# A change to a kernel

A Trainium2 kernel in raw Bass. Each change is traced through the code before it is run; then its result is given, and at the end why.

## The inputs

From the reference program:

~~~python
kernel_name = 'mk_gnn_preln_d1_gnn_r8_425aab'
_drawn_inputs = setup_inputs
def setup_inputs(seed: int=0):
    np.random.seed(seed)
    _w = jnp.asarray
    def _rec_inputs():
        import jax
        import jax.numpy as jnp
        _gk = jax.random.key(seed)
        x = -0.000202 + 1 * jax.random.normal(jax.random.fold_in(_gk, 1), (12500, 128), jnp.float32)
        _s = jax.random.randint(jax.random.fold_in(_gk, 2), (100000,), 0, 12500, jnp.int32)
        _d = jax.random.randint(jax.random.fold_in(_gk, 3), (100000,), 0, 12500, jnp.int32)
        _loop = jnp.arange(12500, dtype=jnp.int32)
        src = jnp.concatenate([_s, _d, _loop])
        dst = jnp.concatenate([_d, _s, _loop])
        _o = jnp.argsort(dst, stable=True)
        src = src[_o]
        dst = dst[_o]
        edge_attr_16 = 0.000254156 + 0.999948 * jax.random.normal(jax.random.fold_in(_gk, 11), (212500, 16), jnp.float32)
        return (x, src, dst, edge_attr_16)
    x, src, dst, edge_attr_16 = _rec_inputs()
    def _L0_gnn_setup():
        import jax, jax.numpy as jnp
        import numpy as np
        N, E = (6250, 100000)
        D, ED, L = (128, 16, 3)
        key = jax.random.key(seed)
        ks = jax.random.split(key, 16)
        inp = {'x': jax.random.normal(ks[0], (N, D), jnp.float32), 'edge_index': jax.random.randint(ks[1], (2, E), 0, N, jnp.int64), 'edge_attr': jax.random.normal(ks[2], (E, ED), jnp.float32), 'enc_w': jax.random.normal(ks[3], (D, D), jnp.float32) / np.sqrt(D), 'enc_b': jnp.zeros((D,), jnp.float32), 'edge_w': jax.random.normal(ks[4], (L, ED, D), jnp.float32) / np.sqrt(ED), 'edge_b': jnp.zeros((L, D), jnp.float32), 'mlp_w1': jax.random.normal(ks[5], (L, D, 2 * D), jnp.float32) / np.sqrt(D), 'mlp_b1': jnp.zeros((L, 2 * D), jnp.float32), 'mlp_w2': jax.random.normal(ks[6], (L, 2 * D, D), jnp.float32) / np.sqrt(2 * D), 'mlp_b2': jnp.zeros((L, D), jnp.float32), 'eps': jnp.zeros((L,), jnp.float32), 'out_w': jax.random.normal(ks[7], (D * (L + 1), D), jnp.float32) / np.sqrt(D * (L + 1)), 'out_b': jnp.zeros((D,), jnp.float32)}
        return inp
    _L0_gnn_all = _L0_gnn_setup()
    _L0_gnn_in = {k: v for k, v in _L0_gnn_all.items() if k in ('enc_w', 'enc_b', 'edge_w', 'edge_b', 'mlp_w1', 'mlp_b1', 'mlp_w2', 'mlp_b2', 'eps', 'out_w', 'out_b')}
    del _L0_gnn_all
    return {'x': x, 'src': src, 'dst': dst, 'edge_attr_16': edge_attr_16, 'L0_gnn_enc_w': _L0_gnn_in['enc_w'], 'L0_gnn_enc_b': _L0_gnn_in['enc_b'], 'L0_gnn_edge_w': _L0_gnn_in['edge_w'], 'L0_gnn_edge_b': _L0_gnn_in['edge_b'], 'L0_gnn_mlp_w1': _L0_gnn_in['mlp_w1'], 'L0_gnn_mlp_b1': _L0_gnn_in['mlp_b1'], 'L0_gnn_mlp_w2': _L0_gnn_in['mlp_w2'], 'L0_gnn_mlp_b2': _L0_gnn_in['mlp_b2'], 'L0_gnn_eps': _L0_gnn_in['eps'], 'L0_gnn_out_w': _L0_gnn_in['out_w'], 'L0_gnn_out_b': _L0_gnn_in['out_b']}
def setup_inputs(seed=0):
    import zlib
    import numpy as np
    out = dict(_drawn_inputs(seed))
    spreads = {'L0_gnn_enc_b': (0.0, 0.1),
     'L0_gnn_edge_b': (0.0, 0.1),
     'L0_gnn_mlp_b1': (0.0, 0.1),
     'L0_gnn_mlp_b2': (0.0, 0.1),
     'L0_gnn_eps': (0.0, 0.1),
     'L0_gnn_out_b': (0.0, 0.1)}
    factors = {}
    for name, (base, spread) in spreads.items():
        noise = np.random.default_rng([zlib.crc32(name.encode()), seed]).standard_normal(out[name].shape)
        drawn = base * np.exp(spread * noise) if base else spread * noise
        out[name] = jnp.asarray(drawn.astype(out[name].dtype))
    for name, factor in factors.items():
        out[name] = (out[name] * factor).astype(out[name].dtype)
    return out
~~~

## The kernel

This version passes the check below. Parts that the changes do not touch are left out, as marked.

~~~python
import concourse.bass as bass
from concourse import mybir
from contextlib import ExitStack
P = 128
D = 128
KE = 16
WIN = 64
TG = 4
EP = P
HB = 8
RING = 16
UT = 4
UC = UT * P
XP = 20
FIRST = 8
LAST = 2
EARLY = 64
NE_PS = 4
NA_PS = 2
AHEAD = 8
KEPT = 5
NTERM = 8
BATCH = 4
NHOT = 2 * BATCH
S0 = 32
N0 = 4
def gnn_kernel(nc, x_t, src_t, dst_t, dst_g, ea_t, enc_w, enc_b, edge_w, edge_b, w1, b1, w2, b2,
               eps, out_w, out_b, out, edges, nodes):
    f32, i32 = mybir.dt.float32, mybir.dt.int32
    ALU, ACT, AX = mybir.AluOpType, mybir.ActivationFunctionType, mybir.AxisListType
    NT = x_t.shape[1] // D
    NP = NT * P
    NI = NT // UT
    ND = (-(-nodes // P) - LAST) // UT
    NU = ND + 1
    NR = ND * UT + LAST
    NTR = -(-edges // EP)
    NG = -(-NTR // TG)
    GL = NTR - (NG - 1) * TG
    NFULL = (NG - 1) // RING
    REST = NG - NFULL * RING
    NTE = src_t.shape[1]
    NGP = NTE // TG
    NB = NGP // HB
    NBU = NG // HB
    NQ = NG // BATCH
    L = w1.shape[0]
    assert REST == RING and NG % (2 * BATCH) == 0 and RING == 2 * AHEAD and AHEAD == HB == 2 * BATCH
    HC = w1.shape[2] // D
    GR = 4
    KA = TG * KE + 1
    parts = [0, FIRST] + list(range(XP, NT + 1, XP))
    NPARTS = len(parts) - 1
    assert NT % XP == 0 and FIRST % UT == 0 and FIRST < XP and XP % UT == 0 and HC == 2 and NI > 8
    assert ND * UT + LAST == -(-nodes // P) and NB == -(-NG // HB) and NGP <= P * GR and NI <= NBU
    h_table = [nc.dram_tensor(f"h_table{u}", (NR * P, D), f32).ap() for u in range(2)]
    h_units = [h[0:ND * UC, :].rearrange("(i p j) d -> p i (j d)", p=P, j=UT) for h in h_table]
    h_last = [h[ND * UC:NR * P, :].rearrange("(p j) d -> p (j d)", j=LAST) for h in h_table]
    spans_dram = nc.dram_tensor("spans", (2, NGP), i32).ap()
    ctx = ExitStack()
    with ctx:
        def sb(name, shape, dt=f32):
            return ctx.enter_context(nc.sbuf_tensor(name, shape, dt))
        def sem(name):
            return ctx.enter_context(nc.semaphore(name))
        def sems(name, n):
            return [sem(f"{name}{i}") for i in range(n)]
        out_acc = sb("out_acc", [P, NT, D])
        agg_t = sb("agg_t", [P, NP + WIN])
        rows = sb("rows", [P, RING, TG, D])
        attr = [sb(f"attr{i}", [KA, HB * EP]) for i in range(2)]
        idx = sb("idx", [P, NTE], i32)
        far_idx = sb("far_idx", [P, TG], i32)
        far_attr = sb("far_attr", [KA, EP])
        terms = sb("terms", [P, NTERM, TG, D])
        onehot = sb("onehot", [P, NHOT, TG, WIN])
        dst_rel = sb("dst_rel", [P, NTE])
        lo = sb("lo", [NGP // GR, 2, GR])
        span = sb("span", [NGP // GR, GR])
        spans_i = sb("spans_i", [NGP // GR, 2, GR], i32)
        base_row = sb("base_row", [1, NGP], i32)
        far_row = sb("far_row", [1, NGP], i32)
        span_row = sb("span_row", [1, NGP], i32)
        span_max = sb("span_max", [1, 1], i32)
        later_lo = [sb(f"later_lo{i}", [1, 2 * NB]) for i in range(2)]
        ends_i = sb("ends_i", [1, ND], i32)
        ends = sb("ends", [1, ND])
        block_i = sb("block_i", [1, NB], i32)
        block_f = sb("block_f", [1, NB])
        no_far = sb("no_far", [1, 1])
        upto = sb("upto", [1, NB + 1])
        unit_at = sb("unit_at", [1, NB + 1], i32)
        extra = sb("extra", [1, 1], i32)
        iota = sb("iota", [P, WIN])
# ... lines 95 to 112 left out
        vs = sb("vs", [P, NT])
        std = sb("std", [P, NT])
        rstd = sb("rstd", [P, NT])
        nmr = sb("nmr", [P, NT])
        hid = sb("hid", [P, HC, UC])
        h_t = sb("h_t", [P, UC])
        h_n = sb("h_n", [P, UT, D])
        p_hn = [rows[:, u, :, :] for u in range(4)]
        p_rows = [rows[:, 4 + u, :, :] for u in range(4)]
        encb_row = h_t[KA - 1:KA, 0:D]
        early = rows[:, 8:12, :, :].rearrange("p r t d -> p (r t d)")
        dst_n = early[0:NGP // GR, 0:GR * TG * EP].bitcast(i32).rearrange("c (g e) -> c g e", g=GR)
        below = early[0:1, 0:NB * ND].rearrange("a (b i) -> a b i", i=ND)
        dst_i = rows[:, 12:16, :, :].rearrange("p r t d -> p (r t d)")[0:EP, 0:NTE].bitcast(i32)
        hot_flat = onehot[:, :, :, :].rearrange("p r t w -> p (r t w)")
        base_all = hot_flat[:, 0:NGP].bitcast(i32)
        iota_i = hot_flat[:, NGP + 6 * NT:NGP + 6 * NT + WIN].bitcast(i32)
        stats = hot_flat[:, NGP:NGP + 6 * NT].rearrange("p (t s) -> p t s", s=6)
        bank = [ctx.enter_context(nc.psum_tensor(f"bank{i}", [P, 512], f32)) for i in range(8)]
        e_ps = [bank[i] for i in (0, 1, 2, 5)]
        agg_ps = bank[3:3 + NA_PS]
        iota_ps = [ps[:, BATCH * WIN:(BATCH + 1) * WIN] for ps in agg_ps]
        zh_ps, zt_ps = bank[6], bank[7]
        turn_ps, enc_ps, h_ps = bank[0:2], bank[3:5], bank[6:8]
        o0_ps = bank[6:8]
# ... lines 138 to 149 left out
        s_eps = sem("s_eps")
        s_ready = sem("s_ready")
        s_stats = sem("s_stats")
        s_var = sem("s_var")
# ... lines 154 to 198 left out
        N_PAR = 7
        N_CONST = 10
        block = ctx.enter_context(nc.Block())
        def by_tile(cols, tiles):
            return cols.rearrange("d (p j) -> d j p", j=tiles)
        def take(eng, s, n):
            eng.wait_ge(s, n)
            eng.sem_clear(s)
        def wait_apart(eng, s, n):
            eng.wait_ge(s, n)
            eng.sem_inc(s_passed[eng.engine], 1)
        def part_ahead(i):
            return (i + 7) // (XP // UT) + 1, (i + 7) % (XP // UT)
        def by_act(i):
            part, u = part_ahead(i)
            return u in (1, 2, 3) if part < NPARTS else i % 2 == 1
        def wait_copied(eng, i):
            alike = sum(by_act(j) == by_act(i) for j in range(i + 1))
            eng.wait_ge(p_copied_a if by_act(i) else p_copied_v, alike)
        def load_extra(eng):
            eng.wait_ge(s_ready, 1)
            return eng.value_load(extra[0:1, 0:1], min_val=0, max_val=NP // WIN + 1)
        def far_passes(eng, n, one_pass, after=None, before=None):
            with eng.If(n > 0):
                if before:
                    before()
                with eng.Fori(0, n):
                    one_pass()
                if after:
                    after()
        def load_unit(eng, hb):
            return eng.value_load(unit_at[0:1, bass.ds(hb, 1)], min_val=0, max_val=ND)
        def unit_before(unit):
            return nc.s_assert_within(unit - 1, 0, ND - 1, skip_runtime_bounds_check_because=(
                "the table holds 1 to ND or 0, and 0 is branched around"))
        def real_tiles(body, k):
            return GL if isinstance(body, int) and k == REST - 1 else TG
        def uses_of_slot(slot):
            return NFULL + (slot < REST)
        def uses_of_half(half):
            return NFULL + (REST > half * HB)
        def load_left(eng):
            return eng.value_load(unit_at[0:1, NBU:NBU + 1], min_val=0, max_val=ND)
        def nodes_left(eng, first, node_body, before=None):
            with eng.If(first < ND):
                if before:
                    before()
                with eng.Fori(first, ND) as i:
                    node_body(i)
        def load_x(eng, part):
            t = slice(parts[part], parts[part + 1])
            eng.dma_start(out_acc[:, t, :], x_t[:, t.start * D:t.stop * D].rearrange("p (t d) -> p t d", d=D))\
               .then_inc(s_x[part], 16)
        @block.sync
        def _(sp):
            for i in range(NI):
                wait_copied(sp, i)
                made = p_rows[i % 4].rearrange("p t d -> p (t d)")
                if i < ND:
                    sp.dma_start(h_units[0][:, i, :], made).then_inc(p_stored[i % 4], 16)
                else:
                    sp.dma_start(h_last[0], made[:, 0:LAST * D]).then_inc(p_stored[i % 4], 16)
                if i == 12:
# ... lines 262 to 276 left out
                if i == 16:
                    sp.dma_start(eps1[:, 0:L], eps.partition_broadcast(P)).then_inc(s_par, 16)
                    sp.dma_start(outw[:, :, :], out_w.rearrange("(l k) n -> k l n", k=D)).then_inc(s_par, 16)
                    sp.dma_start(outb[:, :], out_b.partition_broadcast(P)).then_inc(s_par, 16)
            def load_attr(body, half):
                sp.dma_start(attr[half][0:KA - 1, :], ea_t[:, bass.ds((body * 2 + half) * (HB * EP), HB * EP)])\
                  .then_inc(attr_in[half], 16)
            load_attr(0, 0)
            sp.dma_start(dst_n, dst_g.rearrange("c (g e) -> c g e", g=GR)).then_inc(s_dst, 16)
# ... lines 286 to 289 left out
            for l in range(L):
                def far_pass():
                    with sp.Fori(0, NG) as g:
                        take(sp, f_next, 1)
                        sp.dma_start(far_idx[0:EP, :], src_t[:, bass.ds(g * TG, TG)]).then_inc(f_idx, 16)
                        sp.dma_start(far_attr[0:KA - 1, :], ea_t[:, bass.ds(g * EP, EP)]).then_inc(f_attr, 16)
                def store(i):
                    if l < L - 1:
                        sp.wait_ge(rows_ready, i + (l * NU + 1 + N0))
                        sp.dma_start(h_units[(l + 1) % 2][:, bass.ds(i, 1), :],
                                     h_n[:, :, :].rearrange("p t d -> p (t d)").unsqueeze(1)).then_inc(stored, 16)
                    else:
                        sp.wait_ge(o_added, i + (l * NU + 1 + N0))
                        sp.dma_start(out[:, bass.ds(i * (UT * D), UT * D)].rearrange("p (t d) -> p t d", d=D),
                                     out_acc[:, bass.ds(i * UT, UT), :]).then_inc(s_out, 16)
                def store_unit(hb):
                    unit = load_unit(sp, hb)
                    with sp.If(unit > 0):
                        store(unit_before(unit))
                with nc.Fori(1, NFULL + 1, engines=(mybir.EngineType.SP,), hint_back_edge=True) as c:
                    for half in range(2):
                        sp.wait_ge(e_done, c * RING + (l * NG + half * HB + S0 - HB))
                        load_attr(c, half)
                        store_unit(c * 2 + (half - 2))
                for half in range(2):
                    if l < L - 1:
                        sp.wait_ge(e_done, NFULL * RING + l * NG + half * HB + HB + S0)
                        load_attr(0, half)
                    store_unit(NFULL * 2 + half)
                first = load_left(sp)
                far_passes(sp, n_far, far_pass)
                nodes_left(sp, first, store)
                if l < L - 1:
                    sp.wait_ge(rows_ready, ND + l * NU + (1 + N0))
                    sp.dma_start(h_last[(l + 1) % 2], h_n[:, 0:LAST, :].rearrange("p t d -> p (t d)"))\
                      .then_inc(stored, 16)
            sp.wait_ge(o_added, L * NU + N0)
            sp.dma_start(out[:, ND * UT * D:NR * D].rearrange("p (t d) -> p t d", d=D), out_acc[:, ND * UT:NR, :])\
              .then_inc(s_out, 16)
            sp.wait_ge(stored, (L - 1) * NU * 16 + 16)
            sp.wait_ge(s_out, 16 * NU)
        @block.gpsimd
        def _(g):
            g.sem_inc(stored, 16)
            g.memset(ident[:, :], 0.0).then_inc(s_const, 1)
            g.iota(iota_i, pattern=[[1, WIN]], base=0, channel_multiplier=0).then_inc(s_const, 1)
            g.iota(ends_i[:, :], pattern=[[UC, ND]], base=UC, channel_multiplier=0).then_inc(s_const, 1)
            g.iota(block_i[:, :], pattern=[[1, NB]], base=0, channel_multiplier=0).then_inc(s_const, 1)
            g.memset(eps1[:, L:L + 1], 0.0).then_inc(s_const, 1)
            g.memset(lneps[:, :], 1e-5).then_inc(s_const, 1)
            g.memset(agg_t[:, NP:NP + WIN], 0.0).then_inc(s_const, 1)
            for i in range(2):
                g.memset(later_lo[i][:, NB:2 * NB], float(2 * NP)).then_inc(s_const, 1)
            g.wait_ge(s_const, N_CONST - 1)
            g.affine_select(out=ident[:, :], in_=ident[:, :], compare_op=ALU.not_equal, fill=1.0, base=0,
# ... lines 345 to 359 left out
            def gather(l, dst, index):
                return g.indirect_dma_start(dst, None, h_table[l % 2], bass.IndirectOffsetOnAxis(ap=index, axis=0))
            for u in range(4):
                g.wait_ge(p_stored[u], (NI + 3 - u) // 4 * 16)
            for l in range(L):
                if l:
                    g.wait_ge(stored, l * NU * 16 + 16)
                def far_pass():
                    with g.Fori(0, NG):
                        take(g, f_idx, 16)
                        for j in range(TG):
                            gather(l, rows[0:EP, RING - 1, j, :], far_idx[0:EP, j:j + 1]).then_inc(f_rows, 16)
                        g.wait_ge(f_rows, 16 * TG)
                        g.inc_swdge_sem([f_rows], [16 * TG], mode="sub")
                        g.sem_inc(f_got, 1)
                for group in range(NG):
                    slot = group % RING
                    if l == 0 and group == 0:
                        g.wait_ge(idx_in, 16)
                    if l == 0 and group == EARLY // TG:
                        g.wait_ge(idx_late, 16)
                    if l == 0 and group == HB:
                        g.wait_ge(s_ready, 1)
                    if (l or group >= RING) and group % BATCH == 0:
                        g.wait_ge(agg_done, l * NQ + (group - RING) // BATCH + 1 + S0)
                    tiles = min(TG, NTR - group * TG)
                    if tiles < TG:
                        g.inc_swdge_sem([gathered[slot]], [16 * (TG - tiles)], mode="add")
                    for t in range(group * TG, group * TG + tiles):
                        gather(l, rows[0:EP, slot, t % TG, :], idx[0:EP, t:t + 1]).then_inc(gathered[slot], 16)
                far_passes(g, load_extra(g), far_pass)
        @block.scalar
        def _(act):
            for s in (hid_ready, h_ready):
                act.sem_inc(s, N0)
# ... lines 395 to 400 left out
            def roots(part):
                t = slice(parts[part], parts[part + 1])
                act.wait_ge(s_var, part + 1)
                nc.scalar.activation(std[:, t], var[:, t], ACT.Sqrt, bias=lneps[:, 0:1], scale=1.0 / D)\
                  .then_inc(s_std, 1)
            def normalise(i):
                if i * UT in parts:
                    act.wait_ge(s_norm, parts.index(i * UT) + 1)
                if i >= 4:
                    act.wait_ge(p_turn, i - 3)
                t = i * UT
                nc.scalar.activation(p_hn[i % 4][:, 0, :], out_acc[:, t, :], ACT.Relu, bias=nmr[:, t:t + 1],
                                     scale=rstd[:, t:t + 1]).then_inc(p_norm_a, 1)
            def keep_turned(i):
                act.wait_ge(p_turn, i + 1)
                nc.scalar.activation(agg_t[:, i * UC:(i + 1) * UC], turn_ps[i % 2][:, :], ACT.Relu)\
                  .then_inc(p_kept, 1)
            def copy_rows(i):
                act.wait_ge(p_h, i + 1)
                if i >= 4:
                    act.wait_ge(p_stored[i % 4], i // 4 * 16)
                nc.scalar.copy(p_rows[i % 4], h_ps[i % 2][:, :].rearrange("p (t d) -> p t d", d=D)).then_inc(p_copied_a, 1)
# ... lines 423 to 426 left out
            for i in range(NI):
                keep_turned(i)
                part, u = part_ahead(i)
                if part < NPARTS and u == 4:
                    roots(part)
                if i + 2 < NI:
                    normalise(i + 2)
                if i and by_act(i - 1):
                    copy_rows(i - 1)
            if by_act(NI - 1):
                copy_rows(NI - 1)
            act.sem_inc(placed, S0)
            def keep_terms(l, b, k):
                tiles = real_tiles(b, k)
                act.wait_ge(e_done, b * RING + (l * NG + k + 1 + S0))
                nc.scalar.copy(terms[0:EP, k % NTERM, 0:tiles, :],
                               e_ps[k % NE_PS][0:EP, 0:tiles * D].rearrange("p (t d) -> p t d", d=D))\
                  .then_inc(placed, 1)
            act.wait_ge(s_eps, 1)
            for i in range(NI):
# ... lines 447 to 459 left out
                    act.wait_ge(o0_done, i - 1)
                nc.scalar.activation(hid[:, i % 2, :], enc_ps[i % 2][:, :], ACT.Identity, bias=encb[:, 0:1])\
                  .then_inc(h0_ready, 1)
                tiles = UT if i < ND else LAST
                real = slice(i * UC, i * UC + tiles * P)
                seed = dict(func=ACT.Identity, bias=encb1[:, 0:1], scale=eps1[:, 0:1])
                last = nc.scalar.activation(by_tile(agg_t[:, real], tiles),
                                            enc_ps[i % 2][:, 0:tiles * P].rearrange("d (j p) -> d j p", j=tiles),
                                            **seed)
                if real.stop < (i + 1) * UC:
                    last = nc.scalar.activation(agg_t[:, real.stop:NP], enc_ps[i % 2][:, tiles * P:UC], **seed)
                last.then_inc(seeded0, 1)
                if HB <= i < HB + KEPT:
                    keep_terms(0, 0, i - HB)
            def far_pass():
                with act.Fori(0, NG):
                    take(act, f_sum, 1)
                    nc.scalar.activation(rows[0:EP, RING - 1, :, :], rows[0:EP, RING - 1, :, :], ACT.Relu)\
                      .then_inc(f_msg, 1)
            n_far = load_extra(act)
            def load_weights(l):
                act.dma_start(w1s[:, :], w1[l, :, :]).then_inc(s_w, 16)
                act.dma_start(w2s[:, :, :], w2[l, :, :].rearrange("(c p) n -> p c n", p=D))\
                   .then_inc(s_w, 16)
            for l in range(L):
                load_weights(l)
                def relu_z(i, cols=UC):
                    n = i + l * NU
                    for c, ps in enumerate((zh_ps, zt_ps)):
                        wait_apart(act, z_done, n * HC + (c + 1 + N0))
                        nc.scalar.activation(hid[:, c, 0:cols], ps[:, 0:cols], ACT.Relu,
                                             bias=b1s[:, l * HC + c:l * HC + c + 1])\
                          .then_inc(hid_ready, 1)
                def relu_h(i, cols=UC):
                    n = i + l * NU
                    act.wait_ge(h_done, n + (1 + N0))
                    act.wait_ge(o_done, n + N0)
                    wait_apart(act, seeded, (L - 1) * NU + N0 if l == L - 1 else n + N0)
                    nc.scalar.activation(h_t[:, 0:cols], zh_ps[:, 0:cols], ACT.Relu, bias=b2s[:, l:l + 1])\
                      .then_inc(h_ready, 1)
                def node_body(i):
                    relu_z(i)
                    relu_h(i)
                def edge_body(b):
                    for k in range(RING):
                        half, kk = k // HB, k % HB
                        if kk == 0:
                            unit = load_unit(act, b * 2 + half)
                        act.wait_ge(summed, b * RING + (l * NG + k + 1 + S0))
                        part = rows[0:EP, k, 0:real_tiles(b, k), :]
                        nc.scalar.activation(part, part, ACT.Relu).then_inc(relued, 1)
                        if k + KEPT < RING:
                            keep_terms(l, b, k + KEPT)
                        elif not isinstance(b, int):
                            keep_terms(l, b + 1, k + KEPT - RING)
                        elif l < L - 1:
                            keep_terms(l + 1, 0, k + KEPT - RING)
                        if kk in (3, 5):
                            with act.If(unit > 0):
                                (relu_z if kk == 3 else relu_h)(unit_before(unit))
                with nc.Fori(0, NFULL, engines=(mybir.EngineType.Activation,), hint_back_edge=True) as b:
                    edge_body(b)
                edge_body(NFULL)
                first = load_left(act)
                far_passes(act, n_far, far_pass)
                nodes_left(act, first, node_body)
                relu_z(ND, LAST * P)
                relu_h(ND, LAST * P)
        @block.tensor
        def _(pe):
            pe.sem_inc(e_done, S0)
            pe.sem_inc(agg_done, S0)
# ... lines 532 to 534 left out
            def turn(i):
                pe.wait_ge(p_norm_a, i + 1)
                pe.wait_ge(p_norm_g, i + 1)
                if i >= 2:
                    pe.wait_ge(p_kept, i - 1)
                for j in range(UT):
                    last = nc.tensor.transpose(turn_ps[i % 2][:, j * P:(j + 1) * P], p_hn[i % 4][:, j, :], ident[:, :])
                last.then_inc(p_turn, 1)
            def h0_rows(i):
                pe.wait_ge(p_kept, i + 1)
                if i >= 2:
                    wait_copied(pe, i - 2)
                for j in range(UT):
                    cols = slice((i * UT + j) * P, (i * UT + j + 1) * P)
                    last = nc.tensor.matmul(h_ps[i % 2][:, j * D:(j + 1) * D], agg_t[:, cols], encw[:, :],
                                            start=True, stop=True)
                last.then_inc(p_h, 1)
            def h0_turned(i):
                if i >= 2:
                    pe.wait_ge(seeded0, i - 1)
                nc.tensor.matmul(enc_ps[i % 2][:, :], encw[:, :], agg_t[:, i * UC:(i + 1) * UC], start=True, stop=True)\
                  .then_inc(h0_enc, 1)
            def o0(i):
                pe.wait_ge(h0_ready, i + 1)
                if i >= 2:
                    pe.wait_ge(o0_added, i - 1)
                for j in range(UT):
                    last = nc.tensor.matmul(o0_ps[i % 2][:, j * D:(j + 1) * D], hid[:, i % 2, j * P:(j + 1) * P],
                                            outw[:, 0, :], start=True, stop=True)
                last.then_inc(o0_done, 1)
# ... lines 565 to 572 left out
            def edge_terms(dst, cols, l, tiles=TG):
                return nc.tensor.matmul(dst[0:EP, 0:tiles * D], cols, edgew[:, l, 0:tiles * D], start=True, stop=True)
            def e_terms(l, b, k):
                half, kk = k // HB, k % HB
                if kk == 0:
                    wait_apart(pe, attr_in[half], (b + (l * uses_of_half(half) + 1)) * 16)
                pe.wait_ge(placed, b * RING + (l * NG + k + 1 - NE_PS + S0))
                edge_terms(e_ps[k % NE_PS], attr[half][:, kk * EP:(kk + 1) * EP], l, real_tiles(b, k))\
                    .then_inc(e_done, 1)
            h0_turned(0)
            wait_copied(pe, NI - 2)
            wait_copied(pe, NI - 1)
            for i in range(NI):
                if i + 1 < NI:
                    h0_turned(i + 1)
                o0(i)
                if i == HB:
                    pe.wait_ge(edge_bias, 1)
                if HB <= i < HB + AHEAD:
                    e_terms(0, 0, i - HB)
            pe.wait_ge(seeded0, NI)
            pe.wait_ge(o0_added, NI)
            def window_sums(dst, slot, hot_slot, tiles=TG):
                for j in range(tiles):
                    last = nc.tensor.matmul(dst, rows[0:EP, slot, j, :], onehot[0:EP, hot_slot, j, :],
                                            start=(j == 0), stop=(j == tiles - 1))
                return last
            n_far = load_extra(pe)
            for l in range(L):
                def far_pass():
                    with pe.Fori(0, NG):
                        take(pe, f_attr, 16)
                        edge_terms(e_ps[0], far_attr[:, :], l).then_inc(f_e, 1)
                        take(pe, f_hot, 1)
                        take(pe, f_msg, 1)
                        window_sums(agg_ps[0][:, 0:WIN], RING - 1, NHOT - 1).then_inc(f_agg, 1)
                def node_z(i, cols=UC):
                    n = l * NU + i
                    moving = agg_t[:, bass.ds(i * UC, cols)]
                    pe.wait_ge(o_added, n + N0)
                    nc.tensor.matmul(zh_ps[:, 0:cols], w1s[:, 0:D], moving, start=True, stop=True).then_inc(z_done, 1)
                    pe.wait_ge(rows_ready, (L - 1) * NU + N0 if l == L - 1 else n + N0)
                    nc.tensor.matmul(zt_ps[:, 0:cols], w1s[:, D:2 * D], moving, start=True, stop=True).then_inc(z_done, 1)
                def node_h(i, cols=UC):
                    n = l * NU + i
                    for c in range(HC):
                        pe.wait_ge(hid_ready, n * HC + (c + 1 + N0))
                        last = nc.tensor.matmul(zh_ps[:, 0:cols], w2s[:, c, :], hid[:, c, 0:cols], start=(c == 0),
                                                stop=(c == HC - 1))
                    last.then_inc(h_done, 1)
                def node_out(i, tiles=UT):
                    n = l * NU + i
                    cols = by_tile(h_t[:, 0:tiles * P], tiles)
                    pe.wait_ge(h_ready, n + (1 + N0))
                    if l < L - 1:
                        for j in range(tiles):
                            last = nc.tensor.transpose(zt_ps[:, j * P:(j + 1) * P], cols[:, j, :], ident[:, :])
                        last.then_inc(tr_done, 1)
                    for j in range(tiles):
                        last = nc.tensor.matmul(zh_ps[:, j * D:(j + 1) * D], cols[:, j, :], outw[:, l + 1, :],
                                                start=True, stop=True)
                    last.then_inc(o_done, 1)
                def node_body(i):
                    node_z(i)
                    node_h(i)
                    node_out(i)
                pe.wait_ge(s_w, l * 32 + 32)
                def sums(b, k):
                    batch, i = k // BATCH, k % BATCH
                    if i == 0:
                        pe.wait_ge(hot_made, b * (RING // BATCH) + (l * NQ + batch + 1 + S0))
                    pe.wait_ge(relued, b * RING + (l * NG + k + 1))
                    last = window_sums(agg_ps[batch % NA_PS][:, i * WIN:(i + 1) * WIN], k, k % NHOT, real_tiles(b, k))
                    if i == BATCH - 1:
                        last.then_inc(agg_done, 1)
                def edge_body(b):
                    for k in range(RING):
                        half, kk = k // HB, k % HB
                        if kk == 0:
                            unit = load_unit(pe, b * 2 + half)
                        if k < AHEAD:
                            e_terms(l, b, k + AHEAD)
                        elif not isinstance(b, int):
                            e_terms(l, b + 1, k - AHEAD)
                        elif l < L - 1:
                            e_terms(l + 1, 0, k - AHEAD)
                        sums(b, k)
                        if kk in (2, 4, 6):
                            with pe.If(unit > 0):
                                if kk == 2:
                                    wait_apart(pe, added, b * RING + (l * NG + half * HB + S0))
                                    node_z(unit_before(unit))
                                elif kk == 4:
                                    node_h(unit_before(unit))
                                else:
                                    node_out(unit_before(unit))
                def all_added():
                    wait_apart(pe, added, l * NG + (NG + S0))
                with nc.Fori(0, NFULL, engines=(mybir.EngineType.PE,), hint_back_edge=True) as b:
                    edge_body(b)
                first = load_left(pe)
                edge_body(NFULL)
                far_passes(pe, n_far, far_pass, lambda: take(pe, f_all, 1), all_added)
                nodes_left(pe, first, node_body, all_added)
                all_added()
                node_z(ND, LAST * P)
                node_h(ND, LAST * P)
                node_out(ND, LAST)
        @block.vector
        def _(dve):
# ... lines 683 to 689 left out
            def own(ins):
                step[0] += 1
                ins.then_inc(s_step, 1)
                dve.wait_ge(s_step, step[0])
            dve.wait_ge(s_const, N_CONST)
            def tile_stats(part, first, n):
                if first == 0:
                    dve.wait_ge(s_x[part], 16)
                for t in range(parts[part] + first, parts[part] + first + n):
                    v.bn_stats(stats[:, t, :], out_acc[:, t, :]).then_inc(s_stats, 1)
            def variance(part):
                t = slice(parts[part], parts[part + 1])
                dve.wait_ge(s_stats, parts[part + 1])
                own(v.tensor_tensor(dif[:, t], stats[:, t, 1], stats[:, t, 4], ALU.subtract))
                own(v.scalar_tensor_tensor(out=dif[:, t], in0=dif[:, t], scalar=0.25 * D, in1=dif[:, t], op0=ALU.mult,
                                           op1=ALU.mult))
                own(v.tensor_tensor(vs[:, t], stats[:, t, 2], stats[:, t, 5], ALU.add))
                v.tensor_tensor(var[:, t], dif[:, t], vs[:, t], ALU.add).then_inc(s_var, 1)
                own(v.tensor_tensor(mean[:, t], stats[:, t, 1], stats[:, t, 4], ALU.add))
            def scale_and_shift(part):
                t = slice(parts[part], parts[part + 1])
                dve.wait_ge(s_std, part + 1)
                own(v.reciprocal(rstd[:, t], std[:, t]))
                v.scalar_tensor_tensor(out=nmr[:, t], in0=mean[:, t], scalar=-0.5, in1=rstd[:, t], op0=ALU.mult,
                                       op1=ALU.mult).then_inc(s_norm, 1)
            def copy_rows(i):
                dve.wait_ge(p_h, i + 1)
                if i >= 4:
                    dve.wait_ge(p_stored[i % 4], i // 4 * 16)
                v.tensor_copy(p_rows[i % 4], h_ps[i % 2][:, :].rearrange("p (t d) -> p t d", d=D)).then_inc(p_copied_v, 1)
            def find_spans():
                dve.wait_ge(s_dst, 16)
                own(v.tensor_reduce(lo[:, 0, :], dst_n, AX.X, ALU.min))
                own(v.tensor_reduce(lo[:, 1, :], dst_n, AX.X, ALU.max))
                own(v.tensor_tensor(span[:, :], lo[:, 1, :], lo[:, 0, :], ALU.subtract))
                own(v.tensor_copy(spans_i[:, 0, :], lo[:, 0, :]))
                v.tensor_copy(spans_i[:, 1, :], span[:, :]).then_inc(s_span, 1)
            def find_units():
# ... lines 728 to 732 left out
                cur = 0
                own(v.tensor_reduce(later_lo[cur][:, 0:NB], base_row[:, :].rearrange("a (b g) -> a b g", g=HB), AX.X,
                                    ALU.min))
                reach = 1
                while reach < NB:
                    own(v.tensor_tensor(later_lo[1 - cur][:, 0:NB], later_lo[cur][:, 0:NB],
                                        later_lo[cur][:, reach:NB + reach], ALU.min))
                    cur, reach = 1 - cur, 2 * reach
                own(v.tensor_tensor(below, later_lo[cur][:, 0:NB].unsqueeze(2).broadcast_to([1, NB, ND]),
                                    ends[:, :].unsqueeze(1).broadcast_to([1, NB, ND]), ALU.is_ge))
                done = later_lo
                own(v.tensor_reduce(done[0][:, NB:2 * NB], below, AX.X, ALU.add))
                own(v.tensor_scalar(done[0][:, NB:2 * NB], done[0][:, NB:2 * NB], no_far[:, 0:1], None, ALU.mult))
                own(v.tensor_tensor(done[0][:, NB:2 * NB], done[0][:, NB:2 * NB], block_f[:, :], ALU.subtract))
                for i in range(2):
                    own(v.tensor_scalar(done[i][:, 0:NB], block_f[:, :], 0.0, 1.0, ALU.mult, ALU.add))
                own(v.tensor_copy(done[1][:, NB:2 * NB], done[0][:, NB:2 * NB]))
                cur, reach = 0, 1
                while reach < NB:
                    own(v.tensor_tensor(done[1 - cur][:, NB:2 * NB], done[cur][:, NB:2 * NB],
                                        done[cur][:, NB - reach:2 * NB - reach], ALU.min))
                    cur, reach = 1 - cur, 2 * reach
                own(v.tensor_scalar(done[cur][:, NB:2 * NB], done[cur][:, NB:2 * NB], 1.0, None, ALU.min))
                own(v.tensor_scalar(upto[:, 0:1], block_f[:, 0:1], 0.0, None, ALU.mult))
                own(v.tensor_tensor(upto[:, 1:NB + 1], done[cur][:, NB:2 * NB], block_f[:, :], ALU.add))
# ... lines 758 to 810 left out
            def one_hot(slot, numbers, g, tiles=TG):
                return v.tensor_tensor(onehot[0:EP, slot, 0:tiles, :],
                                       numbers[0:EP, :].unsqueeze(1).broadcast_to([EP, tiles, WIN]),
                                       dst_rel[0:EP, bass.ds(g * TG, tiles)].unsqueeze(2).broadcast_to([EP, tiles, WIN]),
                                       ALU.is_equal)
            def load_base(table, g):
                return dve.value_load(table[0:1, bass.ds(g, 1)], min_val=0, max_val=NP)
            def add_window(base, ps):
                cols = agg_t[:, bass.ds(base, WIN)]
                return v.tensor_tensor(cols, ps, cols, ALU.add)
            def add_terms(slot, ps, tiles=TG):
                part = rows[0:EP, slot, 0:tiles, :]
                return v.tensor_tensor(part, ps[0:EP, 0:tiles * D].rearrange("p (t d) -> p t d", d=D), part, ALU.add)
            def far_pass():
                v.tensor_scalar(iota_far[:, :], iota_far[:, :], float(WIN), None, ALU.add).then_inc(f_shift, 1)
                v.tensor_scalar(far_row[:, :], far_row[:, :], float(WIN), float(NP), ALU.add, ALU.min)\
                 .then_inc(f_shift, 1)
                take(dve, f_shift, 2)
                with dve.Fori(0, NG) as g:
                    dve.sem_inc(f_next, 1)
                    one_hot(NHOT - 1, iota_far[:, :], g).then_inc(f_hot, 1)
                    take(dve, f_e, 1)
                    take(dve, f_got, 1)
                    add_terms(RING - 1, e_ps[0]).then_inc(f_sum, 1)
                    base = load_base(far_row, g)
                    take(dve, f_agg, 1)
                    add_window(base, agg_ps[0][:, 0:WIN]).then_inc(f_add, 1)
                    take(dve, f_add, 1)
            def windows_back():
                v.tensor_copy(iota_far[:, :], iota[:, :]).then_inc(f_shift, 1)
                v.tensor_copy(far_row[:, :], base_row[:, :]).then_inc(f_shift, 1)
                take(dve, f_shift, 2)
                dve.sem_inc(f_all, 1)
# ... lines 844 to 849 left out
            for l in range(L):
                dve.wait_ge(seeded, l * NU + N0)
                def node_take(i, tiles=UT):
# ... lines 853 to 862 left out
                    v.tensor_tensor(acc, zh_ps[:, 0:tiles * P].rearrange("p (t d) -> p t d", d=D), acc, ALU.add)\
                     .then_inc(o_added, 1)
                def one_hots(b, batch):
                    for k in range(batch * BATCH, (batch + 1) * BATCH):
                        last = one_hot(k % NHOT, iota_ps[batch % NA_PS], b * RING + k, real_tiles(b, k))
                    last.then_inc(hot_made, 1)
                def add_group(b, k):
                    tiles = real_tiles(b, k)
                    dve.wait_ge(placed, b * RING + (l * NG + k + 1 + S0))
                    dve.wait_ge(gathered[k], (b + (l * uses_of_slot(k) + 1)) * (16 * TG))
                    part = rows[0:EP, k, 0:tiles, :]
                    v.tensor_tensor(part, terms[0:EP, k % NTERM, 0:tiles, :], part, ALU.add).then_inc(summed, 1)
                def add_groups(b, batch, first, count):
                    for k in range(batch * BATCH + first, batch * BATCH + first + count):
                        add_group(b, k)
                def accumulate(b, batch):
                    at = [dve.snap(bases[k], min_val=0, max_val=NP)
                          for k in range(batch * BATCH, (batch + 1) * BATCH)]
                    dve.wait_ge(agg_done, b * (RING // BATCH) + (l * NQ + batch + 1 + S0))
                    for base, k in zip(at, range(batch * BATCH, (batch + 1) * BATCH)):
                        dve.wait_ge(added, b * RING + (l * NG + k + S0))
                        i = k % BATCH
                        add_window(base, agg_ps[batch % NA_PS][:, i * WIN:(i + 1) * WIN]).then_inc(added, 1)
                def load_bases(b, half):
                    dve.load(bases[half * HB:(half + 1) * HB], base_row[0:1, bass.ds(b * RING + half * HB, HB)])
                def take_unit(hb):
                    unit = load_unit(dve, hb)
                    with dve.If(unit > 0):
                        node_take(unit_before(unit))
                if l == 0:
                    one_hots(0, 0)
                one_hots(0, 1)
                add_groups(0, 0, 0, BATCH)
                with nc.Fori(0, NFULL, engines=(mybir.EngineType.DVE,), hint_back_edge=True) as b:
                    for half in range(2):
                        load_bases(b, half)
                        for batch in range(2 * half, 2 * half + 2):
                            later, then = (b, batch + 1) if batch < 3 else (b + 1, 0)
                            add_groups(later, then, 0, 3)
                            accumulate(b, batch)
                            if batch < 2:
                                one_hots(b, batch + 2)
                            else:
                                one_hots(b + 1, batch - 2)
                            add_groups(later, then, 3, 1)
                            if batch % 2 == 0:
                                take_unit(b * 2 + half)
                for half in range(2):
                    load_bases(NFULL, half)
                    for batch in range(2 * half, 2 * half + 2):
                        if batch < 3:
                            add_groups(NFULL, batch + 1, 0, 3)
                        if batch == 3:
                            take_unit(NFULL * 2 + 1)
                        accumulate(NFULL, batch)
                        if batch < 2:
                            one_hots(NFULL, batch + 2)
                        elif batch == 2 and l < L - 1:
                            one_hots(0, 0)
                        if batch < 3:
                            add_groups(NFULL, batch + 1, 3, 1)
                        if batch == 0:
                            take_unit(NFULL * 2)
                first = load_left(dve)
                far_passes(dve, n_far, far_pass, windows_back, lambda: dve.wait_ge(added, l * NG + (NG + S0)))
                nodes_left(dve, first, node_take)
                node_take(ND, LAST)
def _node_order(n):
    import numpy as np
    units = (-(-n // P) - LAST) // UT
    tiles = -(-n // (P * XP)) * XP
    order = np.arange(tiles * P).reshape(tiles, P).T.copy()
    for first, count in [(i * UT, UT) for i in range(units)] + [(units * UT, LAST)]:
        order[:, first:first + count] = first * P + np.arange(P * count).reshape(P, count)
    return order
def kernel(x, src, dst, edge_attr_16, L0_gnn_enc_w, L0_gnn_enc_b, L0_gnn_edge_w, L0_gnn_edge_b, L0_gnn_mlp_w1,
           L0_gnn_mlp_b1, L0_gnn_mlp_w2, L0_gnn_mlp_b2, L0_gnn_eps, L0_gnn_out_w, L0_gnn_out_b):
# ... lines 940 to 943 left out
    n, e = x.shape[0], src.shape[0]
    ep = -(-e // (EP * TG * HB)) * EP * TG * HB
    src_p = np.zeros(ep, src.dtype)
    src_p[:e] = src
# ... lines 948 to 973 left out
    args = {k: nc.dram_tensor(k, a.shape, mybir.dt.from_np(a.dtype), kind="ExternalInput").ap()
            for k, a in arrays.items()}
    args["out"] = nc.dram_tensor("out", arrays["x_t"].shape, mybir.dt.float32, kind="ExternalOutput").ap()
# ... lines 977 to 980 left out
    y[order] = got
    return y[:n]
~~~

## The check

Each version is built for the chip and then run in the instruction-level simulator with its race detector on. The run must end, and the outputs must be finite and agree with the reference within bounds. A version can fail by a data race, a semaphore race, a deadlock, NaN or inf, wrong values, a read of memory that it has not written, or a refusal by the build. The simulator fills memory that was never written with NaN and refuses most reads of bytes that still belong to an earlier tile.

## Change 1, to the kernel above

~~~diff
--- before.py
+++ after.py
@@ -7,8 +7,9 @@
 WIN = 64
 TG = 4
 EP = P
-HB = 8
-RING = 16
+HB = 4
+RING = 8
+SLOTS = 16
 UT = 4
 UC = UT * P
 XP = 20
@@ -45,7 +46,7 @@
     NBU = NG // HB
     NQ = NG // BATCH
     L = w1.shape[0]
-    assert REST == RING and NG % (2 * BATCH) == 0 and RING == 2 * AHEAD and AHEAD == HB == 2 * BATCH
+    assert REST == RING == AHEAD == 2 * HB and HB == BATCH and NG % RING == 0
     HC = w1.shape[2] // D
     GR = 4
     KA = TG * KE + 1
@@ -67,7 +68,7 @@
             return [sem(f"{name}{i}") for i in range(n)]
         out_acc = sb("out_acc", [P, NT, D])
         agg_t = sb("agg_t", [P, NP + WIN])
-        rows = sb("rows", [P, RING, TG, D])
+        rows = sb("rows", [P, SLOTS, TG, D])
         attr = [sb(f"attr{i}", [KA, HB * EP]) for i in range(2)]
         idx = sb("idx", [P, NTE], i32)
         far_idx = sb("far_idx", [P, TG], i32)
@@ -122,7 +123,7 @@
         encb_row = h_t[KA - 1:KA, 0:D]
         early = rows[:, 8:12, :, :].rearrange("p r t d -> p (r t d)")
         dst_n = early[0:NGP // GR, 0:GR * TG * EP].bitcast(i32).rearrange("c (g e) -> c g e", g=GR)
-        below = early[0:1, 0:NB * ND].rearrange("a (b i) -> a b i", i=ND)
+        below = terms[0:1, :, :, :].rearrange("a r t d -> a (r t d)")[:, 0:NB * ND].rearrange("a (b i) -> a b i", i=ND)
         dst_i = rows[:, 12:16, :, :].rearrange("p r t d -> p (r t d)")[0:EP, 0:NTE].bitcast(i32)
         hot_flat = onehot[:, :, :, :].rearrange("p r t w -> p (r t w)")
         base_all = hot_flat[:, 0:NGP].bitcast(i32)
@@ -232,7 +233,7 @@
             return nc.s_assert_within(unit - 1, 0, ND - 1, skip_runtime_bounds_check_because=(
                 "the table holds 1 to ND or 0, and 0 is branched around"))
         def real_tiles(body, k):
-            return GL if isinstance(body, int) and k == REST - 1 else TG
+            return GL if isinstance(body, int) and body == NFULL and k == REST - 1 else TG
         def uses_of_slot(slot):
             return NFULL + (slot < REST)
         def uses_of_half(half):
@@ -378,8 +379,6 @@
                         g.wait_ge(idx_in, 16)
                     if l == 0 and group == EARLY // TG:
                         g.wait_ge(idx_late, 16)
-                    if l == 0 and group == HB:
-                        g.wait_ge(s_ready, 1)
                     if (l or group >= RING) and group % BATCH == 0:
                         g.wait_ge(agg_done, l * NQ + (group - RING) // BATCH + 1 + S0)
                     tiles = min(TG, NTR - group * TG)
@@ -469,8 +468,10 @@
                 if real.stop < (i + 1) * UC:
                     last = nc.scalar.activation(agg_t[:, real.stop:NP], enc_ps[i % 2][:, tiles * P:UC], **seed)
                 last.then_inc(seeded0, 1)
-                if HB <= i < HB + KEPT:
-                    keep_terms(0, 0, i - HB)
+                if i == AHEAD:
+                    act.wait_ge(s_ready, 1)
+                if AHEAD <= i < AHEAD + KEPT:
+                    keep_terms(0, 0, i - AHEAD)
             def far_pass():
                 with act.Fori(0, NG):
                     take(act, f_sum, 1)
@@ -514,9 +515,9 @@
                             keep_terms(l, b + 1, k + KEPT - RING)
                         elif l < L - 1:
                             keep_terms(l + 1, 0, k + KEPT - RING)
-                        if kk in (3, 5):
+                        if kk in (2, 3):
                             with act.If(unit > 0):
-                                (relu_z if kk == 3 else relu_h)(unit_before(unit))
+                                (relu_z if kk == 2 else relu_h)(unit_before(unit))
                 with nc.Fori(0, NFULL, engines=(mybir.EngineType.Activation,), hint_back_edge=True) as b:
                     edge_body(b)
                 edge_body(NFULL)
@@ -586,10 +587,10 @@
                 if i + 1 < NI:
                     h0_turned(i + 1)
                 o0(i)
-                if i == HB:
+                if i == AHEAD:
                     pe.wait_ge(edge_bias, 1)
-                if HB <= i < HB + AHEAD:
-                    e_terms(0, 0, i - HB)
+                if AHEAD <= i < 2 * AHEAD:
+                    e_terms(0, 0, i - AHEAD)
             pe.wait_ge(seeded0, NI)
             pe.wait_ge(o0_added, NI)
             def window_sums(dst, slot, hot_slot, tiles=TG):
@@ -650,21 +651,18 @@
                         half, kk = k // HB, k % HB
                         if kk == 0:
                             unit = load_unit(pe, b * 2 + half)
-                        if k < AHEAD:
-                            e_terms(l, b, k + AHEAD)
-                        elif not isinstance(b, int):
-                            e_terms(l, b + 1, k - AHEAD)
+                        if not isinstance(b, int):
+                            e_terms(l, b + 1, k)
                         elif l < L - 1:
-                            e_terms(l + 1, 0, k - AHEAD)
+                            e_terms(l + 1, 0, k)
                         sums(b, k)
-                        if kk in (2, 4, 6):
+                        if kk in (2, 3):
                             with pe.If(unit > 0):
                                 if kk == 2:
                                     wait_apart(pe, added, b * RING + (l * NG + half * HB + S0))
                                     node_z(unit_before(unit))
-                                elif kk == 4:
+                                else:
                                     node_h(unit_before(unit))
-                                else:
                                     node_out(unit_before(unit))
                 def all_added():
                     wait_apart(pe, added, l * NG + (NG + S0))
@@ -893,36 +891,25 @@
                     one_hots(0, 0)
                 one_hots(0, 1)
                 add_groups(0, 0, 0, BATCH)
+                take_unit(0)
                 with nc.Fori(0, NFULL, engines=(mybir.EngineType.DVE,), hint_back_edge=True) as b:
-                    for half in range(2):
-                        load_bases(b, half)
-                        for batch in range(2 * half, 2 * half + 2):
-                            later, then = (b, batch + 1) if batch < 3 else (b + 1, 0)
-                            add_groups(later, then, 0, 3)
-                            accumulate(b, batch)
-                            if batch < 2:
-                                one_hots(b, batch + 2)
-                            else:
-                                one_hots(b + 1, batch - 2)
-                            add_groups(later, then, 3, 1)
-                            if batch % 2 == 0:
-                                take_unit(b * 2 + half)
-                for half in range(2):
-                    load_bases(NFULL, half)
-                    for batch in range(2 * half, 2 * half + 2):
-                        if batch < 3:
-                            add_groups(NFULL, batch + 1, 0, 3)
-                        if batch == 3:
-                            take_unit(NFULL * 2 + 1)
-                        accumulate(NFULL, batch)
-                        if batch < 2:
-                            one_hots(NFULL, batch + 2)
-                        elif batch == 2 and l < L - 1:
-                            one_hots(0, 0)
-                        if batch < 3:
-                            add_groups(NFULL, batch + 1, 3, 1)
-                        if batch == 0:
-                            take_unit(NFULL * 2)
+                    for batch in range(2):
+                        load_bases(b, batch)
+                        later, then = (b, 1) if batch == 0 else (b + 1, 0)
+                        add_groups(later, then, 0, 3)
+                        accumulate(b, batch)
+                        one_hots(b + 1, batch)
+                        add_groups(later, then, 3, 1)
+                        take_unit(b * 2 + (batch + 1))
+                load_bases(NFULL, 0)
+                load_bases(NFULL, 1)
+                add_groups(NFULL, 1, 0, 3)
+                accumulate(NFULL, 0)
+                if l < L - 1:
+                    one_hots(0, 0)
+                add_groups(NFULL, 1, 3, 1)
+                take_unit(NFULL * 2 + 1)
+                accumulate(NFULL, 1)
                 first = load_left(dve)
                 far_passes(dve, n_far, far_pass, windows_back, lambda: dve.wait_ge(added, l * NG + (NG + S0)))
                 nodes_left(dve, first, node_take)
~~~

### Trace

1. The main hunks, in order.
 - Constants: `HB` 8→4, `RING` 16→8, new `SLOTS = 16`. The assert is rewritten.
 - `rows` is sized by `SLOTS`, so its bytes do not change.
 - `below` moves from `early` (rows slots 8 to 11) to `terms`.
 - `real_tiles` gains `body == NFULL`.
 - gpsimd loses its `s_ready` wait at `group == HB`.
 - ACT gains an `s_ready` wait at `i == AHEAD`, and its `keep_terms` start is renamed to `AHEAD`.
 - ACT node steps move to kk 2 and 3; PE node steps move to kk 2 and 3, with `node_h` and `node_out` together.
 - PE `e_terms` now always targets the next body.
 - The DVE layer loop is rewritten, with `take_unit(0)` ahead of it.

2. Sizes. Edges are 212500, so NTR=1661, NG=416, GL=1. NFULL=415//8=51 and REST=416-408=8. Padding is to 2048 edges: 104·2048 gives NTE=1664, NGP=416, NB=NBU=104, NQ=104. Nodes give NT=100, NI=25, ND=24, NU=25. The assert reads 8==8==8, HB==BATCH==4, 416%8=0. It holds, as does `NI <= NBU`.

3. `below` needs 104·24=2496 elements; `terms` has 8·4·128=4096. The old `early` had 2048. Can ACT overwrite it while DVE reads it? ACT's only printed writer of `terms` is `keep_terms`, first called at i=8 behind `act.wait_ge(s_ready, 1)`. `load_extra` reads `extra` behind the same semaphore, which marks the tables as ready. The increment is in omitted lines.

4. Does that ACT wait hang? At i=8 ACT has already issued `h0_ready` and `seeded0` for 0 to 8, so DVE may take o0 of units 0 to 8. A hang needs DVE to raise `s_ready` only after a later unit. The call order is omitted; no printed line places it so late. This stays open.

5. The removed gpsimd wait protected `early` and `dst_i`, which are slots 8 to 15. `slot = group % RING` is now 0 to 7, so no gather reaches those slots. Slots 0 to 7 held `p_hn` and `p_rows`; the four `p_stored` waits still precede the gathers. The far pass uses slot 7 under the same name `RING - 1` in gpsimd, ACT, PE and DVE.

6. Gather reuse. Group 8 waits for `agg_done` ≥ 1+S0, which is batch 0, the readers of slots 0 to 3. Group 12 waits for 2+S0. Group 412 waits for 102+S0, covering batch 101 and slots 4 to 7. Each slot gets 52 uses per layer, equal to `uses_of_slot` = 51+1. Group 415 adds 48 by hand for its three missing tiles. The counts agree.

7. Table search with NB=104: reach runs 1 to 64, seven turns. In the first search slices end at most at 168 of 208, and in the second `NB - reach` is at least 40. Seven turns leave `cur`=1, whereas six left 0. `below` reads `later_lo[cur]`, and `done[0]` is rewritten only afterwards; the second search also ends with `done[cur]`. The odd parity is handled in the printed lines.

8. Partial last group. `e_terms(l, b+1, 7)` at b=50 uses a symbolic body, so 512 columns. The stationary operand is the same 128 columns, and only the output width grows; `edgew` is already read that wide. `one_hots(b+1, 1)` at b=50 newly reads `dst_rel` columns 1661 to 1663. Are they written? `dst_rel` and `dst_i` are NTE wide, and `far_pass` reads the same last group with TG tiles; the fill itself is omitted. Consumers in the last body use one tile. Integer body 0 with k=7 now yields TG, as `one_hots(0, 1)` and `e_terms(l + 1, 0, 7)` require.

9. PE and ACT lead. Initially terms 0 to 7 are made at i=8 to 15 and kept 0 to 4 at i=8 to 12. Later PE makes g+8 before sums(g), needing keep(g+4), which ACT does after relu(g-1). ACT keep(g+5) writes terms slot (g+5)%8, last holding g-3; `summed` for g is already awaited. The e_ps bank of g+8 was used by g+4. No overwrite appears.

10. Attributes. SP at c=1, half 0 waits `e_done` ≥ 4+l·416+S0, which is that half finished, then loads block 2 and stores the unit of block 0. PE needs block hb+2 during block hb, and SP loads it before `store_unit(hb)`. Block hb+3 is loaded after that store, and PE wants it only in block hb+1. `attr_in` gets 52 loads per half and layer, equal to `uses_of_half`. At the layer end, block 0 of the next layer loads before `store_unit(102)`, and block 1 after it, when PE reaches block 103. No cycle arises.

11. DVE loop. Trip b=0: add block 1's first three groups, accumulate block 0, make one-hots of block 2 in slots 0 to 3, add the fourth group, `take_unit(1)`. Trip b=50 ends with `take_unit(102)`; the tail does `take_unit(103)`. With `take_unit(0)` that is all 104. `hot_made` gains 2+102=104 per layer, equal to NQ.

12. Could a node unit deadlock? In block hb PE reaches kk=2 and waits `added` through hb-1. DVE's `accumulate(hb-1)` is preceded by three adds of block hb, whose gathers need only `agg_done` of hb-2 and whose terms were kept earlier. ACT relu_z follows keep(4hb+7), so PE's `e_terms(4hb+11)` can pass. ACT relu(4hb+3) needs DVE's fourth add, placed before `take_unit(hb)`. Then node_h feeds relu_h, node_out, node_take. The order closes, and unit 103 likewise needs only `accumulate` of 102.

13. PSUM banks 3 and 4. The Trainium skill's PSUM page makes two engines on one bank and quadrant an error. `one_hots(b+1, batch)` reads iota in the bank of its batch; PE can write that bank again only after the `hot_made` this produces. Meanwhile PE may write the other bank. `accumulate` has awaited `agg_done` before reading. At layer start `one_hots(0, 1)` reads bank 4 before any of PE's sums of that layer.

14. Node buffers. `node_h` writes zh after both `hid_ready` counts, and `node_out` waits `h_ready` before reusing zh. The next `node_z` waits `o_added` and `rows_ready`. Joining the two PE steps removes no wait.

15. Weighing: no certain fault was found. The riskiest access is `below` inside `terms`, closed by `act.wait_ge(s_ready, 1)`; its position relative to DVE's omitted order, and the padded columns of `dst_rel`, remain the residual doubts. The forecast is a pass.

Verdict before the run: it passes the check (chance of passing: 80 in 100).

### Result

The version passed the check.

## Why change 1 passed

A near version read memory that it had not written, or went out of bounds:

~~~text
RuntimeError: Attempt to read data for sbuf tensor onehot (id: 15) accessed memory that's uninitialized
~~~

From that version to this one:

~~~diff
--- before.py
+++ after.py
@@ -234,5 +234,5 @@
                 "the table holds 1 to ND or 0, and 0 is branched around"))
         def real_tiles(body, k):
-            return GL if isinstance(body, int) and k == REST - 1 else TG
+            return GL if isinstance(body, int) and body == NFULL and k == REST - 1 else TG
         def uses_of_slot(slot):
             return NFULL + (slot < REST)
~~~

The easiest place to break is the short last group. `GL` is 1 tile, and with `RING = 8` its slot is `REST - 1` = 7. In body 0 that slot holds a full group, which the prologue reaches with an integer body: `one_hots(0, 1)` covers k = 4 to 7. `body == NFULL` keeps it at `TG` = 4 tiles.

The near version lacks that term, so `one_hots(0, 1)` writes one tile of onehot slot 7. In the first trip `sums(b, 7)` has a symbolic b, takes 4 tiles, and `window_sums` reads tiles 1 to 3. The setup views in `hot_flat` end at column 1080 and those tiles start at 1856, so nothing printed had written them. The message names only `onehot` and uninitialized memory; this reader is likely.

In that version `e_terms(0, 0, 7)` would also fill 128 columns, while the symbolic `keep_terms` copies 512, taking group 3's leftovers in the rest.

Before the change `REST - 1` was 15, and integer body 0 reached only k up to 7, so the shorter test sufficed. The deciding rule, from the code and the message: the reader of a slot must take no more tiles than its writer filled.

On a chip. No chip run of this version is shown, and a pass in the simulator leaves that open.

The trace in hindsight. Step 8 decided it: body 0 with k=7 "now yields TG, as `one_hots(0, 1)` and `e_terms(l + 1, 0, 7)` require"; the near run shows the `one_hots(0, 1)` half of this missing.

Step 14 is false: "`node_h` writes zh after both `hid_ready` counts". The c = 0 matmul writes zh after only `n * HC + 1 + N0`; the second count is awaited before c = 1. This is enough, since the first count follows ACT's read of zh.

The pass settles, for the simulator, step 4's possible hang on `s_ready` and step 8's `dst_rel` columns 1661 to 1663. Both rested on left-out lines, as did step 3's `s_ready` increment.

To carry over. When a ring is shortened, recheck each test that picks out the partial last group by slot number: prologue calls with an integer body may now reach that slot, and the writer must still fill every tile that the reader takes.
